# A change to a kernel

A Trainium2 kernel in raw Bass for eight cores. Each change is traced through the code before it is run; then its result is given, and at the end why.

## The inputs

From the reference program:

~~~python
kernel_name = 'mk_conv_seq_d2_conv_nchw512_594d44'
~~~

The reference program's inputs, by name, type and shape, before any split over the cores:

~~~text
x: float32 [8, 512, 32, 32]
L0_conv_w_qkv: float32 [1536, 512]
L0_conv_w_proj: float32 [512, 512]
L0_conv_gamma: float32 [512]
L0_conv_beta: float32 [512]
L1_conv_norm_w: float32 [512]
L1_conv_norm_b: float32 [512]
L1_conv_qkv_w: float32 [1536, 512]
L1_conv_qkv_b: float32 [1536]
L1_conv_proj_w: float32 [512, 512]
L1_conv_proj_b: float32 [512]
~~~

## The kernel

This version passes the check below. Parts that the changes do not touch are left out, as marked.

~~~python
import math
from contextlib import ExitStack
import concourse.bass as bass
import concourse.mybir as mybir
import numpy as np
F32 = mybir.dt.float32
F16 = mybir.dt.float16
ALU = mybir.AluOpType
ACT = mybir.ActivationFunctionType
AX = mybir.AxisListType
CORES = 8
LAYERS = 2
P = 128
HALF = 64
COLS = 512
GROUP = 64
EPS = 1e-5
WEIGHT_SCALE = 16.0
SHIFT_UNIT = 1024.0
HEADROOM = 256.0
# ... lines 21 to 31 stand in the diff
PART_SLOTS = (13, 28)
# ... lines 33 to 39 stand in the diff
QKV, PROJ = "qkv", "proj"
WEIGHT_SETS = (((0, 0), (QKV, 0, 2), (18, 20, 22, 24)), ((0, 1), (QKV, 0, 3), (3, 5, 7, 9)),
               ((0, 1), (QKV, 1, 0), (20, 22, 24, 26)), ((0, 2), (PROJ, 0), (4, 6, 22, 24)),
               ((0, 2), (QKV, 1, 1), (8, 10, 18, 20)), ((0, 3), (QKV, 1, 2), (7, 9, 11, 13)),
               ((1, 0), (QKV, 1, 3), (18, 20, 22, 24)), ((1, 2), (PROJ, 1), (4, 6, 22, 24)))
def spread(pieces, first, last):
    slots = last + 1 - first
    return {first + n: (-(-pieces * n // slots), -(-pieces * (n + 1) // slots)) for n in range(slots)}
def build_program():
    C, N = 512, 1024
    CT = C // P
    PAIRS = CT
    MT = N // P
    NH = N // COLS
    QT = COLS // P
    PW = 3 * P
    ATT = PAIRS * SLOTS
    UNITS = ATT // MT
    RING = 4
    EXP_SCALE = float(HALF) ** -0.5 / WEIGHT_SCALE ** 2
    UNSCALE = 1.0 / WEIGHT_SCALE ** 2
    SHIFT_BONUS = math.log(HEADROOM) / EXP_SCALE / SHIFT_UNIT
    VW, VL = 136, 72
    assert (MT, NH, 2 * NH * MT) == (8, 2, SLOTS)
    nc = bass.Bass("TRN2", target_bir_lowering=False)
    x = nc.dram_tensor("x", (C, N), F32, kind="ExternalInput").ap()
    w_qkv = [nc.dram_tensor(f"w_qkv{n}", (C, 3 * C), F32, kind="ExternalInput").ap() for n in range(LAYERS)]
    w_proj = [nc.dram_tensor(f"w_proj{n}", (C, C), F32, kind="ExternalInput").ap() for n in range(LAYERS)]
    params_dram = nc.dram_tensor("channel_params", (P, 8 * CT), F32, kind="ExternalInput").ap()
    out = nc.dram_tensor("out", (C, N), F32, kind="ExternalOutput").ap()
    items = []
    for L in range(LAYERS):
        items += [("v", L, 0, 1)]
        for p in range(PAIRS):
            if p < PAIRS - 1:
                items += [("qk", L, p + 1, k) for k in range(4)]
            else:
                items += [("v", L, p, 1)]
            if p:
                items += [("turn", L, p - 1, half) for half in range(NH)]
            if p < PAIRS - 1:
                items += [("v", L, p + 1, half) for half in range(2 if p < PAIRS - 2 else 1)]
            if p == PAIRS - 1:
                items += [("part", L, ot, nh) for ot in range(CT) for nh in range(NH)]
        items += [("turn", L, PAIRS - 1, half) for half in range(NH)]
        items += [("final", L, ot, nh) for ot in range(CT) for nh in range(NH)]
    INDEX = {item: n for n, item in enumerate(items)}
    DVE_FREES = {item: n for n, item in enumerate(i for i in items if i[0] != "part")}
    ACT_FREES = {item: n for n, item in enumerate(i for i in items if i[0] == "part")}
    HIGHS = {item: n for n, item in enumerate(i for i in items if i[0] in ("qk", "v", "turn"))}
# ... lines 90 to 121 stand in the diff
                if n % 3 == 2:
                    evict[QK_FIRST[p] + n + 1].append(("qk", p + 1, n // 3))
        if p:
            for half, t in enumerate(TURN_SLOTS[p]):
                evict[t + 1].append(("turn", p - 1, half))
        def deal(its, size, first, last):
            pieces = [(it, k) for it in its for k in range(size)]
            for t, (k0, k1) in spread(len(pieces), first, last).items():
                parts = {}
                for it, k in pieces[k0:k1]:
                    parts.setdefault(it, []).append(k)
                for it, ks in parts.items():
                    products[t].append((it, ks[0], ks[-1] + 1))
                    if ks[-1] + 1 == size:
                        evict[t + 1].append(it)
        if p < PAIRS - 1:
            deal([("v", p + 1, half) for half in range(2 if p < PAIRS - 2 else 1)], 4 * 3 * CT, *V_SLOTS[p])
        if p == PAIRS - 1:
            deal([("v", p, 1)], 4 * 3 * CT, *LAST_V_SLOTS)
            deal([("part", ot, nh) for ot in range(CT) for nh in range(NH)], 3 * (CT - 1), *PART_SLOTS)
        return maxes, products, evict
    SIDE = [side_slots(p) for p in range(PAIRS)]
    def of_layer(L, it):
        return (it[0], L, *it[1:])
    Q0, Q1, K0, K1 = ("q", 0), ("q", 1), ("k", 0), ("k", 1)
# ... lines 147 to 158 left out
    with ExitStack() as ctx:
        def sb(name, shape, dt):
            return ctx.enter_context(nc.sbuf_tensor(name, shape, dt))
        def bank(name):
            return ctx.enter_context(nc.psum_tensor(name, [P, COLS], F32))
        def sem(name):
            return ctx.enter_context(nc.semaphore(name))
# ... lines 166 to 170 left out
        x_hi = sb("x_hi", [P, CT, N], F16)
        x_lo = sb("x_lo", [P, CT, N], F16)
        q_a = sb("q_a", [P, 2, 2, N], F16)
        q_b = sb("q_b", [P, 2, 2, N], F16)
        k_a = sb("k_a", [P, 2, 2, N], F16)
        k_b = sb("k_b", [P, 2, 2, N], F16)
        v = sb("v", [P, 2, MT, 2, VW], F16)
        p_f32 = sb("p_f32", [P, RING, 2 * COLS], F32)
        p_hi = sb("p_hi", [P, 2, MT, COLS], F16)
        p_lo = sb("p_lo", [P, 2, MT, COLS], F16)
        h_f32 = xy = p_f32
        assert (RING, 2 * COLS) == (CT, N)
        o_pair = sb("o_pair", [P, MT, P], F32)
        o_hi = sb("o_hi", [P, CT, N], F16)
        o_lo = sb("o_lo", [P, CT, N], F16)
        o_hi_f32, o_lo_f32 = (t[:, :, :].rearrange("p c n -> p (c n)").bitcast(F32) for t in (o_hi, o_lo))
        open_whole = {it: o_hi_f32[:, n * COLS:(n + 1) * COLS] for n, it in enumerate((Q0, Q1, K0, K1))}
        open_whole["v"] = o_lo_f32[:, 0:COLS]
        y = sb("y", [P, CT, N], F32)
        squares = p_lo[:, :, :, :].rearrange("p b (t c) n -> p (b t) (c n)", c=N // COLS)
        rows_ident = sb("rows_ident", [P, MT + P], F32)
        row_max, ident, full_rows = rows_ident[:, 0:MT], rows_ident[:, MT:MT + P], rows_ident[:, 0:P]
        group_mean = sb("group_mean", [P, P], F32)
        params = sb("params", [P, 8 * CT], F32)
        no_bias = sb("no_bias", [P, 1], F32)
# ... lines 196 to 202 stand in the diff
        sums1 = sb("sums1", [P, 2, CT], F32)
        x_sums = sb("x_sums", [P, 2, CT], F32)
        xy_sum = sb("xy_sum", [P, CT], F32)
        y_sum, plain, plain_sq, cross = (sb(name, [P, CT], F32) for name in ("y_sum", "plain", "plain_sq", "cross"))
        mean = [sb(f"mean{n}", [P, 2, CT], F32) for n in range(2)]
        square = [sb(f"square{n}", [P, CT], F32) for n in range(2)]
        var = [sb(f"var{n}", [P, CT], F32) for n in range(2)]
        rstd = [sb(f"rstd{n}", [P, CT], F32) for n in range(2)]
        norm_a = [sb(f"norm_a{n}", [P, CT], F32) for n in range(2)]
        norm_b = [sb(f"norm_b{n}", [P, CT], F32) for n in range(2)]
        tmp = [sb(f"tmp{n}", [P, CT], F32) for n in range(2)]
        delta = sb("delta", [P, CT], F32)
# ... lines 215 to 221 stand in the diff
        x_loaded = [sem(f"x_loaded{k}") for k in range(CT)]
        w_loaded = [sem(f"w_loaded{k}") for k in range(CT)]
        pair_loaded = [sem(f"pair_loaded{p}") for p in range(1, PAIRS)]
        next_loaded = [sem(f"next_loaded{n}") for n in range(2)]
        proj_loaded, params_loaded = sem("proj_loaded"), sem("params_loaded")
        const_step, const_ready, params_ready = sem("const_step"), sem("const_ready"), sem("params_ready")
        w_high, w_low, x_high, x_low = sem("w_high"), sem("w_low"), sem("x_high"), sem("x_low")
        x_low_pool = sem("x_low_pool")
        open_made, open_act, open_low, open_rest = sem("open_made"), sem("open_act"), sem("open_low"), sem("open_rest")
        g_made, g_high, g_free, g_free_act = sem("g_made"), sem("g_high"), sem("g_free"), sem("g_free_act")
# ... lines 232 to 238 stand in the diff
        o_made, o_recip, o_read = sem("o_made"), sem("o_recip"), sem("o_read")
        links = sem("links")
        y_made, x1_made, h_made = sem("y_made"), sem("x1_made"), sem("h_made")
        squared, x_squared, x_summed = sem("squared"), sem("x_squared"), sem("x_summed")
        xy_made, xy_summed, xy_own = sem("xy_made"), sem("xy_summed"), sem("xy_own")
        sums_ready = sem("sums_ready")
        mean_made = [sem(f"mean_made{n}") for n in range(2)]
        var_ready = [sem(f"var_ready{n}") for n in range(2)]
        rstd_ready = [sem(f"rstd_ready{n}") for n in range(2)]
        norm_ready = sem("norm_ready")
        out_ready, stored = sem("out_ready"), sem("stored")
        block = ctx.enter_context(nc.Block())
        def own(h):
            return slice(h * HALF, (h + 1) * HALF)
        def shift_row(h):
            return HALF if h == 0 else 0
        def half_cols(nh):
            return slice(nh * COLS, (nh + 1) * COLS)
        def bank_of(item):
            return g_bank[INDEX[item] % 2]
        def free(item):
            return (g_free_act, ACT_FREES[item] + 1) if item[0] == "part" else (g_free, DVE_FREES[item] + 1)
        def stage(L, p):
            if L or p < 2:
                return w_in[:, p % 2, :, :]
            return y[:, :, :].rearrange("p a n -> p (a n)")[:, (p - 2) * CT * PW:(p - 1) * CT * PW]\
                .rearrange("p (k n) -> p k n", k=CT)
        def pair_cols(p):
            return slice(p * PW, (p + 1) * PW)
        def proj_cols(ot):
            return slice(3 * C + ot * P, 3 * C + (ot + 1) * P)
        def qkv_cols(p, which):
            return slice(p * PW + which * P, p * PW + (which + 1) * P)
        def bias(L, column, rows=slice(0, P)):
            return qkv_bias[rows, column:column + 1] if L else no_bias[rows, :]
# ... lines 274 to 280 left out
        def open_part(it):
            return "qk".index(it[0]), it[1]
        @block.sync
        def _(sp):
            def copy_q(L, p, h):
                sp.dma_start(q_a[own(1 - h), p % 2, h, :], q_a[own(h), p % 2, h, :]).then_inc(q_copied[h], 16)
            def copy_k(L, p, h):
                sp.dma_start(k_b[own(h), p % 2, h, :], k_a[own(h), p % 2, h, :]).then_inc(k_copied[h], 16)
            def place_shift(L, p, h, part=None):
                n = MAX_INDEX[("shift", L, p, h, part or 0)]
                sp.wait_ge(max_read, n + 1)
                r, (t0, t1), slot = shift_row(h), (0, MT), h
                if part is not None:
                    t0, t1, slot = part * QT, (part + 1) * QT, 2 * part
                row = q_b[r:r + 1, p % 2, h, t0 * P:t1 * P].rearrange("o (a n) -> o a n", a=t1 - t0)
                done = late_shift_placed if part == 1 else shift_placed[h]
# ... lines 297 to 303 left out
            def load_proj(L, part):
                if part or L:
                    sp.wait_ge(w_low, W_DONE[(PROJ, L if part else L - 1), 1 if part else CT - 1])
                k = 2 * part
# ... lines 308 to 313 left out
            def attend(L):
                for p in range(PAIRS):
                    if p < PAIRS - 1:
                        sp.wait_ge(g_high, HIGHS[("qk", L, p + 1, 1)] + 1)
# ... lines 318 to 320 left out
                    if p < PAIRS - 1:
                        sp.wait_ge(g_high, HIGHS[("qk", L, p + 1, 3)] + 1)
# ... lines 323 to 333 left out
                    if p < PAIRS - 1:
# ... lines 335 to 339 left out
            for p in range(1, PAIRS):
# ... lines 341 to 347 left out
            for n in range(CT * NH):
                ot, nh = n // NH, n % NH
                sp.wait_ge(out_ready, n + 1)
                sp.dma_start(out[ot * P:(ot + 1) * P, half_cols(nh)], y[:, ot, half_cols(nh)]).then_inc(stored, 16)
            sp.wait_ge(stored, 16 * CT * NH)
        @block.gpsimd
        def _(pool):
# ... lines 355 to 363 left out
            step(pool.memset(row_max, 0.0))
            step(pool.memset(group_mean[:, :], 0.0))
            for g in range(P // GROUP):
                area = slice(g * GROUP, (g + 1) * GROUP)
# ... lines 368 to 384 left out
            def open_layer(L):
                for n, it in enumerate(open_rests):
# ... lines 387 to 391 left out
                    if it == "v":
                        ins = pool.tensor_tensor(v[:, 0, 0:QT, :, VL:VL + HALF],
                                                 open_whole["v"].rearrange("p (m h d) -> p m h d", m=QT, h=2),
                                                 v[:, 0, 0:QT, :, 0:HALF], ALU.subtract)
                    else:
                        (which, nh), h = open_part(what), it[1]
                        upper, lower, rows = ((q_a, q_b, own(h)), (k_a, k_a, own(1 - h)))[which]
                        ins = pool.tensor_tensor(lower[rows, 0, h, half_cols(nh)], open_whole[what][own(h), :],
                                                 upper[own(h), 0, h, half_cols(nh)], ALU.subtract)
# ... lines 401 to 424 left out
        def _(pe):
# ... lines 426 to 428 left out
            def v_terms(p, mt):
                rows, terms = slice(mt * P, (mt + 1) * P), []
                for k in range(CT):
                    wh, wl = w_hi[:, k, qkv_cols(p, 2)], w_lo[:, k, qkv_cols(p, 2)]
                    terms += [(x_hi[:, k, rows], wh), (x_hi[:, k, rows], wl), (x_lo[:, k, rows], wh)]
                return terms
            def proj_terms(ot, nh, c0, c1):
                cols, terms = half_cols(nh), []
                for c in range(c0, c1):
                    wh, wl = w_hi[:, c, proj_cols(ot)], w_lo[:, c, proj_cols(ot)]
                    terms += [(wh, o_hi[:, c, cols]), (wh, o_lo[:, c, cols]), (wl, o_hi[:, c, cols])]
                return terms
            def claim(item):
                n = INDEX[item]
                if n >= 2:
                    pe.wait_ge(*free(items[n - 2]))
            def products(item, k0=0, k1=None):
                what, L, a, b = item
                g = bank_of(item)
                areas = [g[:, :]]
                if what == "qk":
                    terms = [t for k in range(CT) for t in qkv_terms(a, b // 2, k, half_cols(b % 2))]
                elif what == "v":
                    terms = [t for j in range(4) for t in v_terms(a, 4 * b + j)]
                    areas = [g[:, j * P:(j + 1) * P] for j in range(4)]
                else:
                    terms = proj_terms(a, b, *((0, CT - 1) if what == "part" else (CT - 1, CT)))
                run = len(terms) // len(areas)
                k1 = len(terms) if k1 is None else k1
                if k0 == 0:
                    claim(item)
                for k in range(k0, k1):
                    last = pe.matmul(areas[k // run], *terms[k], start=(k % run == 0), stop=(k % run == run - 1))
                if k1 == len(terms):
                    last.then_inc(g_made, 1)
# ... lines 464 to 480 stand in the diff
                pe.wait_ge(o_read, L * UNITS + 4 * p + 3 + half)
                g = bank_of(item)
                for j in range(QT):
                    last = pe.transpose(g[:, j * P:(j + 1) * P], o_pair[:, half * QT + j, :], ident[:, :])
                last.then_inc(g_made, 1)
            def scores(L, T):
                p, h, nh, mt = T // SLOTS, (T % SLOTS) // (NH * MT), (T // MT) % NH, T % MT
                st, s, G = p % 2, s_bank[T % 2], L * ATT + T
                if T == 0:
                    pe.wait_ge(open_low, (L + 1) * LOWS)
                if T == 1:
                    pe.wait_ge(open_act, (L + 1) * ACTS)
                if G >= 2:
                    pe.wait_ge(p_made, G - 1)
                if T % (NH * MT) == 0:
                    pe.wait_ge(shift_placed[h], 16 * (L * PAIRS + p + 1))
                for g, t in ((0, 0), (1, 0 if p else QK_FIRST[0] - 1)):
                    if T % SLOTS == t:
                        pe.wait_ge(q_copied[g], 16 * (L * PAIRS + p + 1))
                        pe.wait_ge(k_copied[g], 16 * (L * PAIRS + p + 1))
                if T == MT:
                    pe.wait_ge(late_shift_placed, 16 * (L + 1))
                    pe.wait_ge(open_rest, L * RESTS + OPEN_REST[(Q1, 0)] + 1)
                if T == NH * MT:
                    pe.wait_ge(open_rest, (L + 1) * RESTS)
                keys = slice(mt * P, (mt + 1) * P)
                pe.matmul(s[:, :], k_a[:, st, h, keys], q_a[:, st, h, half_cols(nh)], start=True, stop=False)
                pe.matmul(s[:, :], k_b[:, st, h, keys], q_b[:, st, h, half_cols(nh)], start=False, stop=True)\
                    .then_inc(s_made, 1)
            def weighted_sum(L, u, q):
                p, h, buf = u // 4, (u // 2) % 2, u % 2
                st, o, U = p % 2, o_bank[buf], L * UNITS + u
                if q == 0:
# ... lines 514 to 518 left out
                    if u % 4 == 0:
                        pe.wait_ge(*free(("v", L, p, 1)))
                c = q * (HALF + 1)
                for mt in range(MT):
# ... lines 523 to 525 left out
                    last = pe.matmul(o[:, c:c + HALF + 1], lo, v[:, st, mt, h, 0:HALF + 1], start=False,
                                     stop=(mt == MT - 1))
                if q == QT - 1:
                    last.then_inc(o_made, 1)
            def last_sum(L, mt):
                p, u = PAIRS - 1, UNITS - 1
# ... lines 532 to 538 left out
                for q in range(QT):
                    c, first, last = q * (HALF + 1), mt == 0 and q == 0, mt == MT - 1 and q == QT - 1
                    hi, lo = p_hi[:, buf, mt, q * P:(q + 1) * P], p_lo[:, buf, mt, q * P:(q + 1) * P]
                    pe.matmul(o[:, c:c + HALF + 1], hi, v[:, st, mt, h, 0:HALF + 1], start=first, stop=False,
                              skip_group_check=True)
                    pe.matmul(o[:, c:c + HALF], hi, v[:, st, mt, h, VL:VL + HALF], start=False, stop=False,
                              skip_group_check=True)
                    ins = pe.matmul(o[:, c:c + HALF + 1], lo, v[:, st, mt, h, 0:HALF + 1], start=False, stop=last,
                                    skip_group_check=True)
                if mt == MT - 1:
                    ins.then_inc(o_made, 1)
            def open_products(L, it, k):
                which, nh = open_part(it)
                terms = qkv_terms(0, which, k, half_cols(nh))
                for n, term in enumerate(terms):
                    last = pe.matmul(open_bank[it][:, :], *term, start=(k == 0 and n == 0),
                                     stop=(k == CT - 1 and n == len(terms) - 1))
                if k == CT - 1:
                    last.then_inc(open_made, 1)
            def open_layer(L):
                for k in range(CT):
                    pe.wait_ge(w_low, W_DONE[(QKV, L, 0), k])
                    pe.wait_ge(*x_split(L, k))
                    if k == 0 and L:
                        pe.wait_ge(o_read, L * UNITS)
                        pe.wait_ge(*free(("final", L - 1, CT - 1, NH - 1)))
                    for it in (Q0, K0, K1):
                        open_products(L, it, k)
                pe.wait_ge(open_act, L * ACTS + OPEN_ACT[("high", K1, 0)] + 1)
                if L:
                    pe.wait_ge(p_made, L * ATT)
# ... lines 570 to 576 stand in the diff
                        if k < done:
                            continue
                        c, done = k // run, k + 1
                        last = pe.matmul(open_bank["v"][:, c * P:(c + 1) * P], *terms[k], start=(k % run == 0),
                                         stop=(k % run == run - 1))
                last.then_inc(open_made, 1)
                pe.wait_ge(open_act, L * ACTS + OPEN_ACT[("whole", K1)] + 1)
                pe.wait_ge(open_low, (L + 1) * LOWS)
                size = len(terms)
                products(("v", L, 0, 1), 0, size // 2)
# ... lines 587 to 595 stand in the diff
                for p in range(PAIRS):
                    maxes, side, _ = SIDE[p]
                    for t in range(SLOTS):
# ... lines 599 to 608 stand in the diff
                            turn(L, p - 1, TURN_SLOTS[p].index(t))
                        for it, k0, k1 in side[t]:
                            if it == ("qk", 1, 0) and k0 == 0 and L == 0:
                                pe.wait_ge(const_ready, 2)
                            if it[0] == "qk" and it[2] == 0 and k0 == 0:
                                pe.wait_ge(w_low, W_DONE[(QKV, L, it[1]), CT - 1])
                            if it == ("part", 0, 0) and k0 == 0:
                                pe.wait_ge(w_low, W_DONE[(PROJ, L), CT - 1])
                                pe.wait_ge(*free(("turn", L, PAIRS - 2, 1)))
                            products(of_layer(L, it), k0, k1)
                        if T % MT in SUM_SLOTS and T >= MT:
                            weighted_sum(L, T // MT - 1, SUM_SLOTS[T % MT])
                        if p == PAIRS - 1:
                            for mt in LAST_SUM_SLOTS.get(t, ()):
                                last_sum(L, mt)
            def close(L):
                turn(L, PAIRS - 1, 0)
                for mt in range(1 + max(LAST_SUM_SLOTS[SLOTS - 1]), MT):
                    last_sum(L, mt)
                turn(L, PAIRS - 1, 1)
            def final(L, ot):
                for nh in range(NH):
                    if ot == 0:
                        pe.wait_ge(*free(("turn", L, PAIRS - 1, nh)))
                    products(("final", L, ot, nh))
            def group_means(n):
                if n == 0:
# ... lines 636 to 642 stand in the diff
                ins.then_inc(mean_made[n], 1)
            open_layer(0)
            attend(0)
# ... lines 646 to 652 stand in the diff
            attend(1)
            close(1)
            for ot in range(CT):
                final(1, ot)
        @block.scalar
        def _(act):
            def weights_high(name, k):
                target, source = weight_parts(name, k, w_hi)
                act.activation(target, source, ACT.Copy, scale=WEIGHT_SCALE).then_inc(w_high, 1)
            def later_weights(name, k):
                if name[0] == PROJ:
                    act.wait_ge(proj_loaded, 16 * (2 * name[1] + k // 2 + 1))
                elif name[1] == 0:
                    act.wait_ge(pair_loaded[name[2] - 1], 16)
                else:
                    act.wait_ge(next_loaded[name[2] % 2], 16 * (name[2] // 2 + 1))
                    act.wait_ge(g_made, INDEX[("v", 0, name[2], 1)] + 1)
                weights_high(name, k)
            def open_layer(L):
                for n, (what, it, *h) in enumerate(open_acts):
                    if L == 0 and n in OPEN_WEIGHT_ACTS:
                        later_weights((QKV, 0, 1), OPEN_WEIGHT_ACTS[n])
                    act.wait_ge(open_made, L * len(OPEN_MADE) + OPEN_MADE[it] + 1)
                    source = open_bank[it]
                    if it == "v":
                        target = open_whole["v"] if what == "whole" else v[:, 0, 0:QT, :, 0:HALF]
                        if what == "high":
                            source = source[:, :].rearrange("p (m h d) -> p m h d", m=QT, h=2)
                        else:
                            source = source[:, :]
                        ins = act.activation(target, source, ACT.Copy)
                    else:
                        which, nh = open_part(it)
                        rows = own(h[0]) if h else slice(0, P) if it == Q1 else own(1)
                        target = (q_a, k_a)[which][rows, 0, h[0], half_cols(nh)] if h else open_whole[it][rows, :]
                        ins = act.activation(target, source[rows, :], ACT.Identity, bias=bias(L, which * CT, rows))
                    ins.then_inc(open_act, 1)
                evict(("v", L, 0, 1))
            def evict(item):
                what, L, a, b = item
                act.wait_ge(g_made, INDEX[item] + 1)
                g, cols = bank_of(item), half_cols(b % 2)
                if what == "qk":
                    which, st = b // 2, a % 2
                    for h in range(2):
                        last = act.activation((q_a, k_a)[which][own(h), st, h, cols], g[own(h), :], ACT.Identity,
                                              bias=bias(L, which * CT + a, own(h)))
                    last.then_inc(g_high, 1)
# ... lines 701 to 710 left out
            def exps(L, T):
                u, j, G = T // MT, T // 2, L * ATT + T
                U, s = L * UNITS + u, s_bank[T % 2]
                act.wait_ge(s_made, G + 1)
                if T % MT == 0 and U >= 2:
                    act.wait_ge(o_made, U - 1)
                if T % 2 == 0 and j >= RING:
                    act.wait_ge(p_rest, L * POOL_RESTS + j - RING + 1)
                act.activation(p_f32[:, j % RING, half_cols(T % 2)], s[:, :], ACT.Exp, scale=EXP_SCALE)
                act.activation(p_hi[:, u % 2, T % MT, :], s[:, :], ACT.Exp, scale=EXP_SCALE).then_inc(p_made, 1)
# ... lines 721 to 723 left out
            def attend(L):
                for p in range(PAIRS):
# ... lines 726 to 734 left out
            def close(L):
                evict(("turn", L, PAIRS - 1, 0))
                evict(("turn", L, PAIRS - 1, 1))
# ... lines 738 to 773 left out
        def _(dve):
            def weights_low(name, k):
                high, source = weight_parts(name, k, w_hi)
                target, _ = weight_parts(name, k, w_lo)
                dve.wait_ge(w_high, W_DONE[name, k])
                dve.scalar_tensor_tensor(out=target, in0=source, scalar=WEIGHT_SCALE, in1=high, op0=ALU.mult,
                                         op1=ALU.subtract).then_inc(w_low, 1)
            def qk_low(L, p, which, nh, h, source):
                upper, lower, rows = ((q_a, q_b, own(h)), (k_a, k_a, own(1 - h)))[which]
                c, cols = which * CT + p, half_cols(nh)
                return dve.scalar_tensor_tensor(out=lower[rows, p % 2, h, cols], in0=source[own(h), :],
                                                scalar=bias(L, c, own(h)), in1=upper[own(h), p % 2, h, cols],
                                                op0=ALU.add, op1=ALU.subtract)
            def v_low(p, half, source):
                return dve.tensor_tensor(v[:, p % 2, 4 * half:4 * half + 4, :, VL:VL + HALF],
                                         source[:, :].rearrange("p (m h d) -> p m h d", m=4, h=2),
                                         v[:, p % 2, 4 * half:4 * half + 4, :, 0:HALF], ALU.subtract)
            def evict(item):
                what, L, a, b = item
                g, cols = bank_of(item), half_cols(b % 2)
                if what == "part":
                    if L:
                        dve.wait_ge(g_free_act, ACT_FREES[item] + 1)
                        dve.tensor_tensor(y[:, a, cols], y[:, a, cols], x_f32[:, a, cols], ALU.add).then_inc(y_made, 1)
                    return
                dve.wait_ge(g_high, HIGHS[item] + 1)
                if what == "qk":
                    for h in range(2):
                        last = qk_low(L, a, b // 2, b % 2, h, g)
                elif what == "v":
                    last = v_low(a, b, g)
                else:
                    last = dve.scalar_tensor_tensor(out=o_lo[:, a, cols], in0=g[:, :], scalar=bias(L, 2 * CT + a),
                                                    in1=o_hi[:, a, cols], op0=ALU.add, op1=ALU.subtract)
                last.then_inc(g_free, 1)
            def read_maximum(item):
# ... lines 810 to 830 stand in the diff
                if u % 4 == 0 and U:
                    dve.wait_ge(g_made, INDEX[("turn", L, p - 1, 1) if p else ("turn", L - 1, PAIRS - 1, 1)] + 1)
                o = o_bank[u % 2][:, 0:QT * (HALF + 1)].rearrange("p (q d) -> p q d", d=HALF + 1)
                dve.reciprocal(recip[:, u % 2, :], o[:, :, HALF]).then_inc(o_recip, 1)
                dve.wait_ge(o_recip, U + 1)
                dve.tensor_tensor(o_pair[:, nh * QT:(nh + 1) * QT, own(h)], o[:, :, 0:HALF],
                                  recip[:, u % 2, :].unsqueeze(2).to_broadcast([P, QT, HALF]), ALU.mult)\
                    .then_inc(o_read, 1)
            def open_layer(L):
# ... lines 840 to 865 stand in the diff
                            divide(L, T // MT - 2)
                        for it in evictions[t]:
                            evict(of_layer(L, it))
                        if L == 0 and p == X_SUM_PAIR and t in X_SUM_SLOTS:
                            k = X_SUM_SLOTS[t]
                            dve.tensor_reduce(x_sums[:, 0, k:k + 1], x_f32[:, k, :], AX.X, ALU.add).then_inc(x_summed, 1)
                        if (L, p, t - 1) in WEIGHTS:
                            weights_low(*WEIGHTS[L, p, t - 1])
            def last_rest(L, T):
                u, j = T // MT, T // 2
                dve.wait_ge(p_made, L * ATT + T + 1)
                dve.tensor_tensor(p_lo[:, u % 2, T % MT, :], p_f32[:, j % RING, half_cols(T % 2)],
                                  p_hi[:, u % 2, T % MT, :], ALU.subtract).then_inc(p_rest_last, 1)
            def close(L):
                last_rest(L, ATT - 2)
                divide(L, UNITS - 2)
                last_rest(L, ATT - 1)
                divide(L, UNITS - 1)
                evict(("turn", L, PAIRS - 1, 0))
                evict(("turn", L, PAIRS - 1, 1))
            chain = [0]
            def link(*steps):
                for ins in steps:
                    ins.then_inc(links, 1)
                chain[0] += len(steps)
                dve.wait_ge(links, chain[0])
            def final(L, ot, nh):
                item, cols = ("final", L, ot, nh), half_cols(nh)
                dve.wait_ge(g_made, INDEX[item] + 1)
                if nh == 0:
                    dve.wait_ge(g_free_act, ACT_FREES[("part", L, ot, 1)] + 1)
                    if L:
                        dve.wait_ge(y_made, CT * NH + NH * (ot + 1))
                if L == 0:
                    ins = dve.scalar_tensor_tensor(out=y[:, ot, cols], in0=bank_of(item)[:, :], scalar=UNSCALE,
                                                   in1=y[:, ot, cols], op0=ALU.mult, op1=ALU.add,
                                                   accum_out=sums0[:, 2 * nh, ot:ot + 1])
                    ins.then_inc(g_free, 1)
                    dve.engine_nop().then_inc(y_made, 1)
                else:
                    ins = dve.scalar_tensor_tensor(out=y[:, ot, cols], in0=bank_of(item)[:, :], scalar=UNSCALE,
                                                   in1=y[:, ot, cols], op0=ALU.mult, op1=ALU.add)
                    ins.then_inc(out_ready, 1)
# ... lines 909 to 915 stand in the diff
                                         op0=ALU.add, op1=ALU.subtract).then_inc(var_ready[n], 1)
            def sum_of_xy(ot):
                dve.wait_ge(y_made, NH * (ot + 1))
                dve.scalar_tensor_tensor(out=squares[:, CT + ot, :], in0=y[:, ot, :], scalar=1.0, in1=x_f32[:, ot, :],
                                         op0=ALU.mult, op1=ALU.mult, accum_out=xy_sum[:, ot:ot + 1])
                dve.engine_nop().then_inc(xy_own, 1)
            def factors0():
                a, off, t = norm_a[0][:, :], norm_b[0][:, :], tmp[0][:, :]
                ys, sv, sq, cr = y_sum[:, :], plain[:, :], plain_sq[:, :], cross[:, :]
                total = sums1[:, 0, :]
                dve.wait_ge(x_squared, CT)
                dve.wait_ge(x_summed, CT)
                dve.wait_ge(xy_summed, CT - 1)
                dve.wait_ge(xy_own, 1)
                dve.wait_ge(y_made, NH * CT)
                dve.wait_ge(rstd_ready[0], 1)
                link(dve.tensor_tensor(a, rstd[0][:, :], gain[0][:, :], ALU.mult),
                     dve.tensor_tensor(ys, sums0[:, 0, :], sums0[:, 2, :], ALU.add))
                link(dve.tensor_tensor(t, mean[0][:, 0, :], a, ALU.mult),
                     dve.tensor_tensor(sv, ys, a, ALU.mult),
                     dve.tensor_tensor(sq, sums0[:, 1, :], a, ALU.mult))
                link(dve.tensor_tensor(off, offset[0][:, :], t, ALU.subtract),
                     dve.tensor_tensor(sv, sv, x_sums[:, 0, :], ALU.add),
                     dve.scalar_tensor_tensor(out=sq, in0=xy_sum[:, :], scalar=2.0, in1=sq, op0=ALU.mult, op1=ALU.add))
                link(dve.scalar_tensor_tensor(out=total, in0=off, scalar=float(N), in1=sv, op0=ALU.mult, op1=ALU.add),
# ... lines 941 to 999 left out
def kernel(x, L0_conv_w_qkv, L0_conv_w_proj, L0_conv_gamma, L0_conv_beta, L1_conv_norm_w, L1_conv_norm_b,
# ... lines 1001 to 1008 left out
    def tiled(a):
        return np.asarray(a).reshape(-1, P).T
    shared = {
        "w_qkv0": by_pair(L0_conv_w_qkv), "w_qkv1": by_pair(L1_conv_qkv_w),
        "w_proj0": np.ascontiguousarray(np.asarray(L0_conv_w_proj).T),
        "w_proj1": np.ascontiguousarray(np.asarray(L1_conv_proj_w).T),
# ... lines 1015 to 1021 left out
~~~

## The check

Each version is built for the chip and then run in the instruction-level simulator with its race detector on. The run must end, and the outputs must be finite and agree with the reference within bounds. A version can fail by a data race, a semaphore race, a deadlock, NaN or inf, wrong values, a read of memory that it has not written, or a refusal by the build. The simulator fills memory that was never written with NaN and refuses most reads of bytes that still belong to an earlier tile. The race detector takes semaphore waits and drains, with what follows from them, as order. Queue order serves between TensorE's matmuls and transposes, except in the row-tile case below; on another engine it does not order a compute instruction's write after an earlier compute instruction's read, whatever the distance. It also counts as data races, when nothing orders them, two engines on one PSUM bank and 32-partition quadrant, reads included; two matmuls from different row tiles of one tiling mode into one bank and quadrant; and two Pool instructions in which different Q7 cores both read or both write the same 16 partitions, the cores being counted from each operand's start partition. A wait on an engine's compute instruction covers its earlier compute instructions. Most reads of SBUF or PSUM bytes last written under another tensor's name are refused, padding included.

## Change 1, to the kernel above

~~~diff
--- before.py
+++ after.py
@@ -21,11 +21,11 @@
 SLOTS = 32
 QK_FIRST = (3, 1, 1)
 OPEN_V_FROM = 2
-OPEN_MAX_SLOTS = (0, 4)
-B_SLOTS = ((5, 12), (1, 12), (0, 12), (0, 10))
-SHIFT_B = (12, 12, 12, 12)
-A_SLOTS = ((15, 28), (13, 27), (13, 27))
-SHIFT_A = (28, 28, 27)
+OPEN_MAX_SLOTS = (0, 2)
+B_SLOTS = ((3, 13), (1, 13), (0, 13), (0, 13))
+SHIFT_B = (13, 12, 12, 12)
+A_SLOTS = ((16, 29), (14, 28), (14, 28))
+SHIFT_A = (28, 28, 28)
 TURN_SLOTS = (None, (14, 16), (13, 15), (10, 11))
 V_SLOTS = ((16, 25), (16, 30), (18, 30))
 LAST_V_SLOTS = (0, 5)
@@ -33,7 +33,7 @@
 SUM_SLOTS = {2: 0, 3: 1, 5: 2, 7: 3}
 LAST_SUM_SLOTS = {29: (0,), 30: (1,), 31: (2, 3)}
 OPEN_WEIGHT_ACTS = {8: 0, 9: 1, 10: 2, 12: 3}
-OPEN_WEIGHT_MAXIMA = {1: 0, 3: 1, 5: 2, 7: 3}
+OPEN_WEIGHT_MAXIMA = {0: 0, 1: 1, 2: 2, 3: 3}
 X_SUM_PAIR = 3
 X_SUM_SLOTS = {18: 0, 20: 1, 22: 2, 24: 3}
 X_SQUARE_SLOTS = {13: 0, 17: 1, 21: 2, 25: 3}
@@ -90,32 +90,32 @@
     maxima = []
     for L in range(LAYERS):
         for part in range(2):
-            maxima += [("max", L, 0, 0, nt, mh) for nt in range(part * QT, (part + 1) * QT) for mh in range(2)]
+            maxima += [("max", L, 0, 0, nt) for nt in range(part * QT, (part + 1) * QT)]
             maxima += [("shift", L, 0, 0, part)]
         for p in range(PAIRS):
             for q, h in ((p, 1), (p + 1, 0)):
                 if q < PAIRS:
-                    maxima += [("max", L, q, h, nt, mh) for mh in range(2) for nt in range(MT)] + [("shift", L, q, h, 0)]
+                    maxima += [("max", L, q, h, nt) for nt in range(MT)] + [("shift", L, q, h, 0)]
     MAX_INDEX = {m: n for n, m in enumerate(maxima)}
     SHIFTS = {m: n for n, m in enumerate(m for m in maxima if m[0] == "shift")}
     def side_slots(p):
         looks = p < PAIRS - 1
         maxes = {t: [] for t in range(SLOTS)}
         first, to = B_SLOTS[p]
-        for n in range(2 * MT):
-            maxes[first + n * (to - first) // (2 * MT)].append(("max", p, 1, n % MT, n // MT))
+        for n in range(MT):
+            maxes[first + n * (to - first) // MT].append(("max", p, 1, n))
         maxes[SHIFT_B[p] + 1].append(("shift", p, 1, 0))
         products = {t: [] for t in range(SLOTS)}
         evict = {t: [] for t in range(SLOTS)}
         if p == 0:
             first, to = OPEN_MAX_SLOTS
             for n, t in enumerate(range(first, to)):
-                maxes[t].append(("max", 0, 0, MT - QT // 2 + n // 2, n % 2))
+                maxes[t].append(("max", 0, 0, MT - QT // 2 + n))
             maxes[to + 1].insert(0, ("shift", 0, 0, 1))
         if looks:
             first, to = A_SLOTS[p]
-            for n in range(2 * MT):
-                maxes[first + n * (to - first) // (2 * MT)].append(("max", p + 1, 0, n % MT, n // MT))
+            for n in range(MT):
+                maxes[first + n * (to - first) // MT].append(("max", p + 1, 0, n))
             maxes[SHIFT_A[p] + 1].append(("shift", p + 1, 0, 0))
             for n in range(3 * CT):
                 products[QK_FIRST[p] + n].append((("qk", p + 1, n // 3), 4 * (n % 3), 4 * (n % 3) + 4))
@@ -196,7 +196,6 @@
         qkv_bias, proj_bias = params[:, 0:3 * CT], params[:, 3 * CT:4 * CT]
         gain = (params[:, 4 * CT:5 * CT], params[:, 6 * CT:7 * CT])
         offset = (params[:, 5 * CT:6 * CT], params[:, 7 * CT:8 * CT])
-        maxes = sb("maxes", [P, 2, 2, MT], F32)
         shift_rows = sb("shift_rows", [MT, 3, P], F16)
         recip = sb("recip", [P, 2, QT], F32)
         sums0 = sb("sums0", [P, 3, CT], F32)
@@ -215,7 +214,7 @@
         res_bias = sb("res_bias", [P, CT], F32)
         minus_half = sb("minus_half", [P, CT], F32)
         s_bank = [bank("s_bank0"), bank("s_bank1")]
-        m_bank = [bank("m_bank0"), bank("m_bank1")]
+        m_banks = ctx.enter_context(nc.psum_tensor("m_banks", [P, 2 * COLS], F32))
         o_bank = [bank("o_bank0"), bank("o_bank1")]
         g_bank = [bank("g_bank0"), bank("g_bank1")]
         open_bank = {Q0: o_bank[0], Q1: o_bank[1], K0: g_bank[0], K1: g_bank[1], "v": s_bank[1]}
@@ -232,7 +231,6 @@
         q_copied = [sem(f"q_copied{h}") for h in range(2)]
         k_copied = [sem(f"k_copied{h}") for h in range(2)]
         max_made, max_read = sem("max_made"), sem("max_read")
-        rows_joined = sem("rows_joined")
         shift_placed = [sem("shift_placed0"), sem("shift_placed1")]
         late_shift_placed = sem("late_shift_placed")
         s_made, p_made, p_rest, p_rest_last = sem("s_made"), sem("p_made"), sem("p_rest"), sem("p_rest_last")
@@ -464,17 +462,18 @@
             def maximum(item):
                 what, L, p, h, *rest = item
                 n = MAX_INDEX[item]
-                if n >= 2:
-                    pe.wait_ge(max_read, n - 1)
-                m = m_bank[n % 2]
+                if n:
+                    pe.wait_ge(max_read, n)
+                m = m_banks
                 if what == "shift":
-                    pe.wait_ge(rows_joined, SHIFTS[item] + 1)
                     pe.transpose(m[:, 0:P], full_rows, ident).then_inc(max_made, 1)
                 else:
-                    nt, mh = rest
+                    nt, = rest
                     rows = slice(0, P) if p else own(h)
-                    pe.matmul(m[:, :], q_a[rows, p % 2, h, nt * P:(nt + 1) * P], k_a[rows, p % 2, h, half_cols(mh)],
-                              start=True, stop=True).then_inc(max_made, 1)
+                    for mh in range(2):
+                        last = pe.matmul(m[:, half_cols(mh)], q_a[rows, p % 2, h, nt * P:(nt + 1) * P],
+                                         k_a[rows, p % 2, h, half_cols(mh)], start=True, stop=True)
+                    last.then_inc(max_made, 1)
             def turn(L, p, half):
                 item = ("turn", L, p, half)
                 claim(item)
@@ -570,7 +569,8 @@
                 terms = [t for j in range(QT) for t in v_terms(0, j)]
                 run, done = len(terms) // QT, 0
                 for n in range(2 * QT):
-                    maximum(("max", L, 0, 0, n // 2, n % 2))
+                    if n % 2 == 0:
+                        maximum(("max", L, 0, 0, n // 2))
                     if n < CT:
                         open_products(L, Q1, n)
                     for k in range(len(terms) * max(0, n + 1 - OPEN_V_FROM) // (2 * QT - OPEN_V_FROM)):
@@ -587,9 +587,9 @@
                 pe.wait_ge(const_ready, 1)
                 maximum(("shift", L, 0, 0, 0))
                 pe.wait_ge(open_act, L * ACTS + OPEN_ACT[("high", Q1, 0)] + 1)
-                rest = range(2 * QT, 2 * MT - OPEN_MAX_SLOTS[1])
+                rest = range(QT, MT - OPEN_MAX_SLOTS[1])
                 for n in rest:
-                    maximum(("max", L, 0, 0, n // 2, n % 2))
+                    maximum(("max", L, 0, 0, n))
                     a = size // 2 + (n - rest.start) * (size // 2) // len(rest)
                     products(("v", L, 0, 1), a, size // 2 + (n + 1 - rest.start) * (size // 2) // len(rest))
             def attend(L):
@@ -599,10 +599,8 @@
                         T = p * SLOTS + t
                         scores(L, T)
                         for m in maxes[t]:
-                            if m == ("max", p + 1, 0, 0, 0):
+                            if m == ("max", p + 1, 0, 0):
                                 pe.wait_ge(q_copied[0], 16 * (L * PAIRS + p + 2))
-                                pe.wait_ge(*free(("qk", L, p + 1, 2)))
-                            if m == ("max", p + 1, 0, 0, 1):
                                 pe.wait_ge(*free(("qk", L, p + 1, 3)))
                             maximum(of_layer(L, m))
                         if p and t in TURN_SLOTS[p]:
@@ -636,7 +634,7 @@
                     pe.wait_ge(squared, CT)
                 else:
                     pe.wait_ge(sums_ready, 1)
-                means = m_bank[n][:, 0:2 * CT].rearrange("p (s c) -> p s c", s=2)
+                means = m_banks[:, n * COLS:n * COLS + 2 * CT].rearrange("p (s c) -> p s c", s=2)
                 ins = pe.matmul(means, group_mean[:, :], (sums0, sums1)[n][:, 0:2, :], start=True, stop=bool(n))
                 if n == 0:
                     ins = pe.matmul(means[:, 0, :], group_mean[:, :], sums0[:, 2, :], start=False, stop=True)
@@ -646,7 +644,7 @@
             close(0)
             for ot in range(CT):
                 final(0, ot)
-            pe.wait_ge(max_read, MAX_INDEX[("max", 1, 0, 0, 0, 0)])
+            pe.wait_ge(max_read, MAX_INDEX[("max", 1, 0, 0, 0)])
             for n in range(2):
                 group_means(n)
             open_layer(1)
@@ -810,21 +808,14 @@
                 what, L, p, h, *rest = item
                 n = MAX_INDEX[item]
                 dve.wait_ge(max_made, n + 1)
-                m = m_bank[n % 2]
+                m = m_banks
                 if what == "shift":
                     tiles, slot = (MT, h) if p or h else (QT, 2 * rest[0])
                     dve.tensor_scalar(shift_rows[0:tiles, slot, :], m[0:tiles, 0:P], -1.0 / SHIFT_UNIT, SHIFT_BONUS,
                                       ALU.mult, ALU.add).then_inc(max_read, 1)
                 else:
-                    nt, mh = rest
-                    dve.tensor_reduce(maxes[:, h, mh, nt:nt + 1], m[:, :], AX.X, ALU.max).then_inc(max_read, 1)
-            def join_rows(item):
-                _, L, p, h, part = item
-                t = slice(0, MT) if p or h else slice(part * QT, (part + 1) * QT)
-                target = row_max if p or h else row_max[:, 0:QT]
-                dve.wait_ge(max_read, MAX_INDEX[item])
-                dve.tensor_reduce(target, maxes[:, h, :, t].rearrange("p m t -> p t m"), AX.X, ALU.max)\
-                    .then_inc(rows_joined, 1)
+                    nt = rest[0] if p or h else rest[0] % QT
+                    dve.tensor_reduce(row_max[:, nt:nt + 1], m[:, :], AX.X, ALU.max).then_inc(max_read, 1)
             def divide(L, u):
                 h, nh, U, p = (u // 2) % 2, u % 2, L * UNITS + u, u // 4
                 dve.wait_ge(o_made, U + 1)
@@ -840,26 +831,19 @@
                 for it, h in open_lows:
                     dve.wait_ge(open_act, L * ACTS + OPEN_ACT[("high", it, h)] + 1)
                     qk_low(L, 0, *open_part(it), h, open_bank[it]).then_inc(open_low, 1)
-                for n in range(2 * QT):
-                    read_maximum(("max", L, 0, 0, n // 2, n % 2))
+                for n in range(QT):
+                    read_maximum(("max", L, 0, 0, n))
                     if L == 0 and n in OPEN_WEIGHT_MAXIMA:
                         weights_low((QKV, 0, 1), OPEN_WEIGHT_MAXIMA[n])
-                join_rows(("shift", L, 0, 0, 0))
                 read_maximum(("shift", L, 0, 0, 0))
-                for n in range(2 * QT, 2 * MT - OPEN_MAX_SLOTS[1]):
-                    read_maximum(("max", L, 0, 0, n // 2, n % 2))
+                for n in range(QT, MT - OPEN_MAX_SLOTS[1]):
+                    read_maximum(("max", L, 0, 0, n))
                 evict(("v", L, 0, 1))
             def attend(L):
                 for p in range(PAIRS):
                     maxes_at, _, evictions = SIDE[p]
                     for t in range(SLOTS):
                         T = p * SLOTS + t
-                        if T == OPEN_MAX_SLOTS[1]:
-                            join_rows(("shift", L, 0, 0, 1))
-                        if t == SHIFT_B[p]:
-                            join_rows(("shift", L, p, 1, 0))
-                        if p < PAIRS - 1 and t == SHIFT_A[p]:
-                            join_rows(("shift", L, p + 1, 0, 0))
                         for m in maxes_at[t]:
                             read_maximum(of_layer(L, m))
                         if T % MT == 0 and T >= 2 * MT:
@@ -909,7 +893,7 @@
                     dve.engine_nop().then_inc(g_free, 1)
             def variance(n):
                 dve.wait_ge(mean_made[n], 1)
-                means = m_bank[n][:, 0:2 * CT].rearrange("p (s c) -> p s c", s=2)
+                means = m_banks[:, n * COLS:n * COLS + 2 * CT].rearrange("p (s c) -> p s c", s=2)
                 link(dve.tensor_copy(mean[n][:, :, :], means))
                 link(dve.tensor_tensor(square[n][:, :], mean[n][:, 0, :], mean[n][:, 0, :], ALU.mult))
                 dve.scalar_tensor_tensor(out=var[n][:, :], in0=mean[n][:, 1, :], scalar=EPS, in1=square[n][:, :],
~~~

### Trace

1. Diff in order:
 - Constants: the maxima slots become one per row tile, shift slots move, and `OPEN_WEIGHT_MAXIMA` becomes `{0: 0, 1: 1, 2: 2, 3: 3}`.
 - `maxima` and `side_slots`: items lose `mh`, so there are 8 per head instead of 16.
 - SBUF `maxes` goes. PSUM `m_bank[0..1]` becomes `m_banks` [P, 1024].
 - `rows_joined` goes.
 - PE `maximum`: waits `max_read >= n`, then does two matmuls and one increment.
 - PE open and attend loops are renumbered, and one `free` wait is dropped.
 - `group_means` and `variance` take slices of `m_banks`.
 - DVE: `join_rows` goes, and the reduce writes `row_max` directly.

2. Order of the items. `maximum` and `read_maximum` both count by `MAX_INDEX`, so issue order must match the list.
 - Opening: PE does max 0..3 (indices 0..3), shift part 0 (4), then `range(4, 6)` gives nt 4, 5 (5, 6).
 - Pair 0: slots 0 and 1 carry nt 6 and 7 (`MT - QT // 2 + n`; 7, 8). `maxes[3].insert(0, shift)` gives 9. B starts in slot 3 behind it, at slots 3,4,5,6,8,9,10,11 (10..17), with its shift at slot 14 (18). A is at 16,17,19,20,22,24,25,27 and its shift at 29.
 - Pair 1: B at 1,2,4,5,7,8,10,11, shift 13; A at 14,15,17,19,21,22,24,26, shift 29. Pair 3: B at 0..11, shift 13.
 
 The sequence agrees with the list, all slots are below 32, and DVE walks the same lists.

3. Is the two-bank area safe with one buffer? PE does `pe.wait_ge(max_read, n)` before item n, so all n earlier reads have finished. The two matmuls write columns 0:512 and 512:1024, one bank each. Only the second increments `max_made`; matmuls complete in program order, so it covers the first. DVE reads after `max_made >= n + 1`. PE cannot touch either bank until that read increments `max_read`, so no bank has two engines at once. The Trainium skill's advanced-details page says one instruction may read several PSUM banks on TRN2, and VectorE may read PSUM, so the [P, 1024] reduce is legal. Bank total: 2 s + 2 m + 2 o + 2 g = 8.

4. Row tiles: pair 0 uses `rows = own(h)`, 64 rows at partition 0 or 64. Do nt 7 of h 0 and nt 0 of h 1 meet in a bank? Between them stand the full-height shift transpose and two `max_read` waits. Each matmul pair itself shares one row tile and takes different banks. Ordered.

5. Removed `rows_joined`. The transpose reads `full_rows`, that is `row_max` and part of `ident`. Its `max_read >= n` now covers the reduces that write `row_max[:, nt:nt + 1]`, because those reduces carry the increment. For pair 0, h 0, `rest[0] % QT` fills columns 0..3 for either part, and the shift takes `tiles = QT`. Otherwise columns 0..7 are all rewritten. The next reduce overwrites a column only after `max_made` of a later PE item, which covers the transpose's read. Columns 4..7 hold zeros from `pool.memset(row_max, 0.0)` until the first eight-column set.

6. The first DVE write of `row_max` moves from after eight reads to the first read. Is Pool's memset ordered before it? In the opening, printed PE code waits `const_ready` only at the shift, which is too late for that reduce. DVE's opening shows no const wait either, but its preamble, Pool's increments and `x_split` are left out. In the old order, the DVE waits between the first read and `join_rows` were `max_made`, its own `max_read`, and `w_high` for the second weight set. The printed PE code adds no Pool wait between those maxima, and ACT's `later_weights` here waits a load. So no printed wait in that interval brings Pool order; whatever ordering exists must come earlier. This remains the one point that unseen lines decide.

7. Deadlock through the moved weights. After read 0, DVE waits for `w_high` piece 0, issued by ACT before open act 8.
 - PE loop: n=0 max 0; n=2 max 1 needs `max_read` 1, reached before that wait; Q1 completes at n=3. So Q1 does not depend on the weights.
 - n=4 needs `max_read` 2, thus piece 0. n=6 needs `max_read` 3, thus pieces 0 and 1. V follows.
 - Old: Q1 needed max 3, `max_read` 2, before piece 0; V needed max 7, `max_read` 6, thus pieces 0 and 1 as well.
 
 The dependencies of Q1 and V on ACT are identical in depth: the order of `open_acts`, though unseen, gives no new cycle. Piece 3 follows read 3, and V needs only `max_read` 3, so it closes too.

8. Opening V products: 48 terms; 24 first, then n=4 gives 24..36 and n=5 gives 36..48. Complete, with one `g_made`.

9. Operand readiness at moved slots.
 - h 1 of pair 0 now starts at slot 3. `scores` waits all `open_act` at T=1 and `q_copied[1]`, `k_copied[1]` at slot `QK_FIRST[0] - 1` = 2. Those precede it.
 - Pair p+1, h 0: one item reads both key halves. It waits `q_copied[0]` and `free(("qk", L, p + 1, 3))`; the same counter's larger value covers the dropped `qk 2` wait.
 - DVE evicts qk 3 at slot 15 in pair 0 and 13 later, while A starts at 16 or 14. The last maxima item on DVE's path there is the shift at slot 14 or 13, already issued by PE.
 - h 1 of later pairs begins after `scores` at t=0 waited both copies, including pair 3 slot 0 because `scores` precedes the maxima.

10. Shift placement: `place_shift` waits `max_read` of the shift. B's shift is at slot 14 or 13, and PE's wait on `shift_placed[1]` stands at slot 16. The first-pair late shift at slot 3 feeds the wait at T=8. In any SP order, its waits on qk 1 and qk 3 come from ACT by slot 15 or 13, before PE blocks at slot 16 or 14. No cycle. DVE's divide at slot 16 of pair 1 waits for the turn PE issues at slot 16, where no maximum stands.

11. Norm statistics: means 0 go into bank 0 and means 1 into bank 1, after `max_read` reached all of layer 0. Layer 1's first maximum overwrites both banks. PE first waits on `x_split(1, k)`, whose input is normalised from factors derived from both `variance` copies; `variance` links its copy before going on. The intermediate lines are partly left out, but the old layout depended on the same path.

12. Weighing: no fault follows from the printed lines. The riskiest access is the direct reduce into `row_max`. Towards PE it is closed by `pe.wait_ge(max_read, n)`; towards Pool's memset it rests on earlier ordering not printed. The single two-bank buffer is serial but sound, and maxima values are unchanged. The forecast is a pass, with a race on `row_max` as the main residual risk.

Verdict before the run: it passes the check (chance of passing: 85 in 100).

### Result

The version passed the check. It also gave the right result on a Trainium2 chip.

## Why change 1 passed

A near version deadlocked:

~~~text
DeadlockException: Deadlock detected!
simulate(): machine quiescent with 5 timeline(s) still parked — deadlock:
  Core 0: PE waits for DVE, DVE waits for PE.
  Core 0: PE is stuck at I-929 (EventSemaphore, just before kernel.py:474): g_free (Sem129) is 4 and must be >= 5. DVE I-7872 (TensorScalarPtr, kernel.py:782) would add 1, but comes 4 instructions after I-7868, where DVE is stuck; 65 more instructions would add to it.
  Core 0: DVE is stuck at I-7868 (EventSemaphore, just before kernel.py:818): max_made (Sem135) is 19 and must be >= 20. PE I-932 (Matmult, kernel.py:474) would add 1, but comes 3 instructions after I-929, where PE is stuck; 126 more instructions would add to it.
[cut]
~~~

From that version to this one:

~~~diff
--- before.py
+++ after.py
@@ -24,7 +24,7 @@
 OPEN_MAX_SLOTS = (0, 2)
 B_SLOTS = ((3, 13), (1, 13), (0, 13), (0, 13))
-SHIFT_B = (13, 13, 13, 13)
-A_SLOTS = ((15, 28), (13, 27), (13, 27))
-SHIFT_A = (28, 28, 27)
+SHIFT_B = (13, 12, 12, 12)
+A_SLOTS = ((16, 29), (14, 28), (14, 28))
+SHIFT_A = (28, 28, 28)
 TURN_SLOTS = (None, (14, 16), (13, 15), (10, 11))
 V_SLOTS = ((16, 25), (16, 30), (18, 30))
~~~

The tightest place is the first maximum of the next pair. One item now multiplies both key halves, so PE first waits `pe.wait_ge(*free(("qk", L, p + 1, 3)))`. DVE frees that item in `evictions[t]` at slot `QK_FIRST[p]` + 12: 15 in pair 0, 13 in pairs 1 and 2. Within a slot DVE runs `read_maximum` before `evict`.

The near version started A at 15, 13, 13, the eviction's own slots. DVE therefore waited for the maximum (`max_made` 19, must be >= 20: item 19 is pair 1, head 0, row tile 0) before adding the fifth `g_free`, while PE waited for that fifth one before the matmul. That is the message exactly: 4, must be >= 5.

A_SLOTS of 16, 14, 14 put the eviction one slot ahead. `SHIFT_B` of 12 in pairs 1 and 2 keeps head 1's shift at slot 13, before A at 14, as the item list requires; a fault from that in the near version was not run.

Before change 1, A also started at 15. There the first item used key half 0 and its only wait on a free was for qk 2; half 1 came eight items later.

The rule comes from the code and the message: an in-order engine must issue the free before its wait on work that needs it.

The trace in hindsight. The forecast was right. Step 9 decided it: it set the qk 3 eviction at 15 and 13 against A at 16 and 14, and checked that the last maxima item on DVE's path to those evictions is an earlier shift. Step 2's slots and indices recount correctly; its index 19 for the first A item, implied by the shift at 18, agrees with the message. 

Step 6 rested on left-out lines for Pool's memset of `row_max`; the pass settles that the detector finds it ordered, though the ordering line stays unprinted. Steps 7, 10 and 11 also leaned partly on left-out ACT, SP and normalisation lines. Step 12 named `row_max` the riskiest access, while the margin the near run exposes is the single slot in step 9.

To carry over. When two work items are merged so that one waits for a later buffer free, find the slot where the freeing engine issues that free, and its order against the same engine's wait for the merged item; here they must be in that order even within one slot.
